# Pre-norm block: head-axis attention, then SwiGLU with NF4-rounded weights

A Trainium2 kernel in Tile, and a series of changes to it. Each change is traced through the code, then its result is given.

The kernel normalizes each token, then runs three sweeps of eight iterations (Q, K, V), each sweep forming its projection with the seven products of a Winograd scheme on TensorE. Attention over the heads of each token and the residual follow as generators that are stepped by `part()` inside later iterations; DRAM tiles such as `qD`, `pD`, `xd` and `x1d` carry data between phases. Meanwhile the generator `background` rounds the feed-forward weights to NF4 on ScalarE and VectorE, and `flush` steps `finish`, which transposes each result on TensorE and stores it in `wd`. The last phase computes SwiGLU mostly in the same scheme and `down` adds its projection to `x1d` group by group, the last group into the output. TensorE runs in code order under `manual_schedule`; all other order comes from the tracked reads and writes of tiles and from the slots of each tag.

## The inputs

The reference program's inputs, by name, type and shape:

~~~text
L0_attn_hidden_states: float32 [1, 2048, 1024]
L0_attn_wq: float32 [1024, 1024]
L0_attn_bq: float32 [1024]
L0_attn_wk: float32 [1024, 1024]
L0_attn_bk: float32 [1024]
L0_attn_wv: float32 [1024, 1024]
L0_attn_bv: float32 [1024]
L0_attn_wl: float32 [1024, 1024]
L0_attn_bl: float32 [1024]
L0_ffn_w1: float32 [2752, 1024]
L0_ffn_w2: float32 [2752, 1024]
L0_ffn_w3: float32 [1024, 2752]
~~~

## The kernel

This version passes the check below.

~~~python
import math
from contextlib import ExitStack
import numpy as np
import concourse.bass as bass
import concourse.tile as tile
from concourse import mybir
from concourse.bass import ts
from concourse.masks import make_identity
from concourse._compat import with_exitstack
FP = mybir.dt.float32
AF = mybir.ActivationFunctionType
ALU = mybir.AluOpType
AX = mybir.AxisListType
PSUM = bass.MemoryType.PSUM
P = 128
S = 2048
E = 1024
NH = 32
D = 32
F = 2752
EPS = 1e-5
BLOCK = 64
KC = E // P
NT = S // P
NFULL = F // P
HALF = F - NFULL * P
TB = 512
NTBP = S // (2 * TB)
RATE = 0.67
XOPS = ("B11", "B12", "B21", "B22", "T1", "T2", "T3", "T4")
GROUPS = [list(range(g, min(g + 4, NFULL + 1))) for g in range(0, NFULL + 1, 4)]
BIG = float(2.0**100)
NF4_CODE = np.array(
    [-1.0, -0.6961928009986877, -0.5250730514526367, -0.39491748809814453,
     -0.28444138169288635, -0.18477343022823334, -0.09105003625154495, 0.0,
     0.07958029955625534, 0.16093020141124725, 0.24611230194568634,
     0.33791524171829224, 0.44070982933044434, 0.5626170039176941,
     0.7229568362236023, 1.0],
    dtype=np.float32,
)
NF4_BOUNDS = (NF4_CODE[:-1] + NF4_CODE[1:]) * np.float32(0.5)
NNEG = 7
def above(b):
    return float(np.nextafter(b, np.float32(1)))
STEPS = [("<", above(NF4_BOUNDS[NNEG - 1]), -float(NF4_CODE[NNEG - 1]))]
STEPS += [("-", above(NF4_BOUNDS[i]), -float(NF4_CODE[i])) for i in range(NNEG - 2, 0, -1)]
STEPS += [("<", above(NF4_BOUNDS[0]), None), (">", float(NF4_BOUNDS[-1]), None)]
STEPS += [("+", float(NF4_BOUNDS[i]), float(NF4_CODE[i + 1])) for i in range(NNEG, 14)]
assert NF4_CODE[0] == -1 and NF4_CODE[-1] == 1 and len(STEPS) == 15
@with_exitstack
def preln_block_kernel(
    ctx: ExitStack,
    tc: tile.TileContext,
    x: bass.AP,
    wqT: bass.AP,
    wkT: bass.AP,
    wvT: bass.AP,
    qb: bass.AP,
    kb: bass.AP,
    vb: bass.AP,
    w1: bass.AP,
    w2: bass.AP,
    w3: bass.AP,
    out: bass.AP,
):
    nc = tc.nc
    xf = x.flatten_outer_dims()
    of = out.flatten_outer_dims()
    const = ctx.enter_context(tc.tile_pool(name="const", bufs=1))
    ident = const.tile([P, P], FP, name="ident")
    make_identity(nc, ident)
    eps = const.tile([P, 1], FP, name="eps")
    nc.gpsimd.memset(eps, EPS)
    mhalf = const.tile([P, 1], FP, name="mhalf")
    nc.gpsimd.memset(mhalf, -0.5)
    x1d = [tc.dram_tile([P, E], FP, name=f"x1d{i}") for i in range(NT)]
    xd = {
        (op, t): tc.dram_tile([P, 4, TB], FP, name=f"xd{op}_{t}")
        for op in XOPS
        for t in range(NTBP)
    }
    wd = {}
    dqp = ctx.enter_context(tc.tile_pool(name="dq", bufs=2))
    fs = ctx.enter_context(tc.tile_pool(name="fs", bufs=2))
    hook = {"scale": "ACT"}
    def mean_var(pool, src, dst):
        st = pool.tile([P, 2, 6], FP, tag="st", name="st")
        for j in range(2):
            nc.vector.bn_stats(st[:, j, :], src[:, ts(j, 512)])
        nc.vector.bn_aggr(dst, st.rearrange("p a b -> p (a b)"))
    def inv_std(dst, var):
        nc.gpsimd.tensor_tensor(dst, var, eps, ALU.add)
        nc.gpsimd.tensor_tensor(dst, dst, mhalf, ALU.pow)
    jobs = []
    for g in GROUPS:
        for c in g:
            jobs += [("1", c), ("2", c)] if c < NFULL else [("12", c)]
        jobs += [("3", c) for c in g]
    def load_w(kind, c):
        h0, hn = c * P, min(P, F - c * P)
        t = dqp.tile([P, E], FP, tag="wn", name="wn", bufs=3)
        if kind == "3":
            nc.sync.dma_start(
                t[:, : KC * hn].rearrange("p (k h) -> p k h", h=hn),
                w3[:, h0 : h0 + hn].rearrange("(k p) h -> p k h", p=P),
            )
        elif kind == "12":
            nc.sync.dma_start(t[:hn, :], w1[h0 : h0 + hn, :])
            nc.sync.dma_start(t[hn : 2 * hn, :], w2[h0 : h0 + hn, :])
        else:
            nc.sync.dma_start(t, (w1 if kind == "1" else w2)[h0 : h0 + hn, :])
        return t
    wops = {}
    def finish(kind, c, v):
        hn = min(P, F - c * P)
        q = hn if kind == "3" else P
        if kind != "2":
            wops["t"] = dqp.tile([P, 8, 4, P], FP, tag="wop", name="wop", bufs=1)
        o = wops["t"]
        first = 2 if kind == "2" else 0
        for half in range(2):
            pt = hook["psum"](half)
            for k in range(4):
                j = 4 * half + k
                nc.tensor.transpose(pt[:q, k, :], v[:, j * q : (j + 1) * q], ident)
            nc.scalar.copy(o[:q, first + half], pt[:q])
            yield
        if kind == "1":
            return
        if kind == "2":
            a11, a12, a21, a22, s1, s2, s3, s4 = (o[:, n] for n in range(8))
            nc.vector.tensor_tensor(s1, a21, a22, ALU.add)
            nc.vector.tensor_tensor(s2, s1, a11, ALU.subtract)
            nc.vector.tensor_tensor(s3, a11, a21, ALU.subtract)
            nc.vector.tensor_tensor(s4, a12, s2, ALU.subtract)
        n = 8 if kind == "2" else 2
        d = tc.dram_tile([q, n, 4, P], FP, name=f"wd{kind}_{c}")
        nc.sync.dma_start(d, o[:q, :n])
        wd[kind, c] = d
    pending, step = [], {}
    def flush(steps=3):
        for _ in range(steps):
            if pending and next(pending[0], flush) is flush:
                pending.pop(0)
    def scaled(dst, src, by, nb):
        for n in range(nb):
            nc.scalar.mul(dst[:, ts(n, BLOCK)], src[:, ts(n, BLOCK)], by[:, n : n + 1])
    def width(kind, c):
        return KC * min(P, F - c * P) if kind == "3" else E
    def absmax(kind, c, wn):
        w = width(kind, c)
        nb = w // BLOCK
        v = wn[:, :w]
        am = fs.tile([P, 16], FP, tag="am", name="am")
        rc = fs.tile([P, 16], FP, tag="rc", name="rc")[:, :nb]
        nc.vector.tensor_reduce(
            am[:, :nb],
            v.rearrange("p (b e) -> p b e", e=BLOCK),
            AX.X,
            ALU.max,
            apply_absolute_value=True,
        )
        nc.vector.scalar_tensor_tensor(rc, am[:, :nb], 0.0, am[:, :nb], ALU.is_equal, ALU.add)
        nc.vector.reciprocal(rc, rc)
        scaled(v, v, rc, nb)
        return am
    def background():
        ready = load_w(*jobs[0])
        ahead = load_w(*jobs[1])
        am = absmax(*jobs[0], ready)
        yield
        for n, (kind, c) in enumerate(jobs):
            wn, wa = ready, am
            ready = ahead
            if n + 2 < len(jobs):
                ahead = load_w(*jobs[n + 2])
            w = width(kind, c)
            v = wn[:, :w]
            r = dqp.tile([P, E], FP, tag="r", name="r", bufs=2)[:, :w]
            for i, (side, edge, code) in enumerate(STEPS):
                if i == 0:
                    nc.vector.tensor_scalar(r, v, edge, code, ALU.is_lt, ALU.mult)
                elif side == "<":
                    nc.vector.scalar_tensor_tensor(r, v, edge, r, ALU.is_lt, ALU.max)
                elif side == ">":
                    nc.vector.scalar_tensor_tensor(r, v, edge, r, ALU.is_gt, ALU.subtract)
                else:
                    t = dqp.tile([P, E], FP, tag="sg", name="sg")[:, :w]
                    by = BIG if side == "+" else -BIG
                    nc.scalar.activation(t, v, AF.Copy, bias=-edge * by, scale=by)
                    nc.vector.scalar_tensor_tensor(r, t, code, r, ALU.min, ALU.max)
                step["n"] = i
                yield
                if i == 9 and n + 1 < len(jobs):
                    am = absmax(*jobs[n + 1], ready)
                    yield
            if hook["scale"] == "ACT" or n % 2:
                scaled(r, r, wa, w // BLOCK)
            else:
                r3 = r.rearrange("p (b e) -> p b e", e=BLOCK)
                f = wa[:, : w // BLOCK].unsqueeze(2).to_broadcast([P, w // BLOCK, BLOCK])
                nc.vector.tensor_tensor(r3, r3, f, ALU.mult)
            pending.append(finish(kind, c, r))
            yield
    bg = background()
    def advance(n):
        for _ in range(n):
            next(bg, None)
    def until(kind, c):
        while (kind, c) not in wd:
            if pending:
                flush(1)
            else:
                next(bg)
    left, right = ExitStack(), ExitStack()
    wpool = ctx.enter_context(tc.tile_pool(name="op", bufs=1, side="left"))
    pair = left.enter_context(tc.tile_pool(name="pair", bufs=1, side="left"))
    ps_pj = left.enter_context(tc.tile_pool(name="ps_pj", bufs=1, space=PSUM, side="left"))
    small = right.enter_context(tc.tile_pool(name="small", bufs=2, side="right"))
    ctx.enter_context(tc.manual_schedule(engines={nc.tensor.engine}))
    NP = NT // 2
    SA11, SA12, SA22, S1, S2, S3, S4 = range(7)
    SA21 = -1
    qD = [tc.dram_tile([P, 32, NH], FP, name=f"qD{i}") for i in range(NT)]
    pD = [tc.dram_tile([P, 32, NH], FP, name=f"pD{i}") for i in range(NT)]
    opD = [tc.dram_tile([P, 7, 4, P], FP, name=f"opD{p}") for p in range(NP)]
    opV = [tc.dram_tile([P, 7, 4, P], FP, name=f"opV{p}") for p in range(NP)]
    given = {"q": wqT, "k": wkT, "v": wvT}
    wtD = {
        (m, n): tc.dram_tile([P, 4, TB], FP, name=f"wtD{m}{n}")
        for m in "kv"
        for n in range(1, 5)
    }
    hook["pool"] = (ps_pj, "x", 2)
    def bank(nm):
        pool, tag, bufs = hook["pool"]
        return pool.tile([P, TB], FP, tag=tag, name=nm, bufs=bufs)
    hook["psum"] = lambda half: bank("ptw").rearrange("p (k h) -> p k h", h=P)
    def block(m, k, n):
        return given[m][ts(k, 512), ts(n, 512)].rearrange("(k p) n -> p k n", p=P)
    W = {}
    def new_w(name):
        W[name] = wpool.tile([P, 4, TB], FP, tag=name, name=f"w{name}")
        return W[name]
    RAW = {"B11": (0, 0), "B21": (1, 0), "B22": (1, 1)}
    def load_W(m, name):
        src = block(m, *RAW[name]) if name in RAW else wtD[m, int(name[1])]
        nc.sync.dma_start(new_w(name), src)
    def load_bias(b, nm):
        t = wpool.tile([P, 32], FP, tag=nm, name=nm)
        for g in range(4):
            nc.scalar.dma_start(t[g * 32 : (g + 1) * 32, :], b)
        return t
    def normed(src, dst):
        mv = small.tile([P, 2], FP, tag="mv", name="mv")
        rs = small.tile([P, 1], FP, tag="rs", name="rs")
        mean_var(small, src, mv)
        inv_std(rs, mv[:, 1:2])
        nc.vector.tensor_scalar(dst, src, mv[:, 0:1], rs, ALU.subtract, ALU.mult)
        return dst
    def mm4(dst, w, xop, start, stop):
        for k in range(4):
            nc.tensor.matmul(
                dst,
                w[:, k, :],
                xop[:, k, :],
                start=start and k == 0,
                stop=stop and k == 3,
                skip_group_check=True,
            )
    def products(A, fill, used=lambda name: None, apart=None):
        def mul(dst, a, w, start, stop):
            mm4(dst, A[:, a], W[w], start, stop)
            used(w)
        def copied(nm, src):
            t = pair.tile([P, TB], FP, tag=nm, name=nm)
            nc.scalar.copy(t, src)
            return t
        z = ps_pj.tile([P, TB], FP, tag="z", name="z")
        mul(z, SA11, "B11", True, False)
        g0 = copied("g0", z)
        q = ps_pj.tile([P, TB], FP, tag="q", name="q")
        mul(q, S3, "T3", True, False)
        s7 = copied("s7", q)
        fill(7)
        mul(z, S2, "T2", False, False)
        u2 = copied("u2", z)
        fill(6)
        r = bank("r")
        mul(r, SA12, "B21", True, True)
        ce = pair.tile([P, E], FP, tag="C0", name="ce")
        co = pair.tile([P, E], FP, tag="C1", name="co")
        nc.vector.tensor_tensor(ce[:, 0:512], g0, r, ALU.add)
        fill(2)
        mul(z, S1, "T1", False, apart is not None)
        u4 = copied("u4", z)
        nc.vector.tensor_tensor(co[:, 512:], u4, s7, ALU.add)
        fill(5)
        if apart is None:
            mul(z, S4, "B22", False, True)
            nc.scalar.copy(ce[:, 512:], z)
        else:
            y = apart.tile([P, TB], FP, tag="y", name="y", bufs=1)
            mul(y, S4, "B22", True, True)
            nc.vector.tensor_tensor(ce[:, 512:], u4, y, ALU.add)
        fill(3)
        mul(q, SA22, "T4", False, True)
        nc.vector.tensor_tensor(co[:, 0:512], u2, q, ALU.add)
        fill(4)
        return ce, co
    def differences(t, a21):
        nc.vector.tensor_tensor(t[:, S1], a21, t[:, SA22], ALU.add)
        nc.vector.tensor_tensor(t[:, S2], t[:, S1], t[:, SA11], ALU.subtract)
        nc.vector.tensor_tensor(t[:, S3], t[:, SA11], a21, ALU.subtract)
        nc.vector.tensor_tensor(t[:, S4], t[:, SA12], t[:, S2], ALU.subtract)
    def qk_T(t, c, b):
        nc.vector.transpose(t, c.rearrange("p (h d) -> p h d", d=D))
        nc.vector.tensor_tensor(t, t, b.unsqueeze(2).to_broadcast([P, 32, 32]), ALU.add)
    def v_T(t, c, b):
        nc.vector.transpose(
            t.rearrange("p m d -> p d m"), c.rearrange("p (t d) -> p d t", d=D)
        )
        nc.vector.tensor_tensor(t, t, b.unsqueeze(1).to_broadcast([P, 32, 32]), ALU.add)
    def scores(at, qd, kd, part):
        for s in range(16 * part, 16 * part + 16):
            c, s4 = s % 4, s // 4
            for g in range(4):
                r = slice(g * 32, (g + 1) * 32)
                nc.tensor.matmul(
                    at[c * 32 : (c + 1) * 32, g, s4 * 32 : (s4 + 1) * 32],
                    qd[r, :, s],
                    kd[r, :, s],
                    start=True,
                    stop=True,
                )
    def context(at, prT, vd, part):
        for s4 in range(4 * part, 4 * part + 4):
            for g in range(4):
                m = 8 * g + s4
                for c in range(4):
                    r = slice(c * 32, (c + 1) * 32)
                    nc.tensor.matmul(
                        at[g * 32 : (g + 1) * 32, c, s4 * 32 : (s4 + 1) * 32],
                        prT[r, m, :],
                        vd[r, m, :],
                        start=True,
                        stop=True,
                    )
    sweep = ExitStack()
    work = sweep.enter_context(tc.tile_pool(name="workq", bufs=1, side="right"))
    ps_t = sweep.enter_context(tc.tile_pool(name="ps_t", bufs=3, space=PSUM, side="right"))
    xt = {}
    def load_x(i):
        xt[i] = work.tile([P, E], FP, tag="x", name="xt", bufs=2)
        nc.sync.dma_start(xt[i], xf[ts(i, P), :])
    def normed_x(i):
        return normed(xt.pop(i), work.tile([P, E], FP, tag="xn", name="xn", bufs=2))
    class Inputs:
        def __init__(self, p):
            self.p = p
            self.xn = [normed_x(2 * p + j) for j in range(2)]
            self.A = pair.tile([P, 7, 4, P], FP, tag="A", name="A", bufs=2)
            self.V = work.tile([P, 7, 4, P], FP, tag="AV", name="AV")
            self.a21 = work.tile([P, 4, P], FP, tag="A21", name="A21")
            self.v21 = work.tile([P, 4, P], FP, tag="V21", name="V21")
        def transposes(self, j):
            for half in range(2):
                pt = ps_t.tile([P, 4, P], FP, tag="pt", name="pt")
                for k in range(4):
                    nc.tensor.transpose(pt[:, k, :], self.xn[j][:, ts(4 * half + k, P)], ident)
                n = (SA11, SA12, SA21, SA22)[2 * j + half]
                a, v = (self.a21, self.v21) if n == SA21 else (self.A[:, n], self.V[:, n])
                nc.scalar.copy(a, pt)
                nc.scalar.copy(
                    v.rearrange("p k (c m) -> p k c m", c=4),
                    pt.rearrange("p k (m c) -> p k c m", c=4),
                )
        def finished(self):
            differences(self.A, self.a21)
            nc.sync.dma_start(opD[self.p], self.A)
        def finished_v(self):
            differences(self.V, self.v21)
            nc.sync.dma_start(opV[self.p], self.V)
    load_x(0)
    load_x(1)
    load_W("q", "B11")
    load_W("q", "B22")
    nc.sync.dma_start(new_w("T1"), block("q", 0, 1))
    load_W("q", "B21")
    qb_sb, kb_sb, vb_sb = (load_bias(b, nm) for b, nm in ((qb, "qb"), (kb, "kb"), (vb, "vb")))
    warm = ps_t.tile([P, 4, P], FP, tag="pt", name="warm")
    for _ in range(16):
        nc.tensor.transpose(warm[:, 0, :], ident, ident)
    nxt = Inputs(0)
    nxt.transposes(0)
    nxt.transposes(1)
    nxt.finished()
    b12 = W["T1"]
    nc.vector.tensor_tensor(new_w("T3"), W["B22"], b12, ALU.subtract)
    nc.vector.tensor_tensor(b12, b12, W["B11"], ALU.subtract)
    nc.vector.tensor_tensor(new_w("T2"), W["B22"], b12, ALU.subtract)
    nc.vector.tensor_tensor(new_w("T4"), W["B21"], W["T2"], ALU.subtract)
    def weight_chunk(m, k):
        b = {}
        for nm in ("B11", "B12", "B21", "B22"):
            b[nm] = work.tile([P, TB], FP, tag=f"c{nm}", name=f"c{nm}")
            nc.sync.dma_start(b[nm], block(m, int(nm[1]) - 1, int(nm[2]) - 1)[:, k, :])
        t3 = work.tile([P, TB], FP, tag="cT3", name="cT3")
        nc.vector.tensor_tensor(t3, b["B22"], b["B12"], ALU.subtract)
        nc.vector.tensor_tensor(b["B12"], b["B12"], b["B11"], ALU.subtract)
        nc.vector.tensor_tensor(b["B22"], b["B22"], b["B12"], ALU.subtract)
        nc.vector.tensor_tensor(b["B21"], b["B21"], b["B22"], ALU.subtract)
        for n, t in ((1, b["B12"]), (2, b["B22"]), (3, t3), (4, b["B21"])):
            nc.sync.dma_start(wtD[m, n][:, k, :], t)
    def next_W(m):
        return lambda name: load_W(m, name)
    def load_A(src, p):
        t = pair.tile([P, 7, 4, P], FP, tag="A", name="A", bufs=2)
        nc.sync.dma_start(t, src[p])
        return t
    for p in range(NP):
        more = p + 1 < NP
        now = nxt
        if more:
            load_x(2 * p + 2)
            load_x(2 * p + 3)
            nxt = Inputs(p + 1)
        def fill(n):
            if n in (7, 3):
                flush(1)
            if n == 5 and more:
                nxt.transposes(0)
                nxt.transposes(1)
            advance(0 if n == 5 else 1)
        cs = products(now.A, fill, (lambda name: None) if more else next_W("k"), ps_t)
        flush(1)
        if more:
            nxt.finished()
        for j in range(2):
            t = work.tile([P, 32, NH], FP, tag="qd", name="qd", bufs=2)
            qk_T(t, cs[j], qb_sb)
            nc.sync.dma_start(qD[2 * p + j], t)
        now.finished_v()
        weight_chunk("kv"[p // 4], p % 4)
        advance(2)
        if p == NP - 2:
            first = load_A(opD, 0)
    sweep.close()
    sweep, sweep_at = ExitStack(), ExitStack()
    work = sweep.enter_context(
        tc.tile_pool(name="workk", bufs=1, side="right", reuse_waits="tile")
    )
    ps_at = sweep_at.enter_context(
        tc.tile_pool(name="ps_at", bufs=1, space=PSUM, side="right", reuse_waits="tile")
    )
    def softmax_T(at):
        sc = at[:, :, 0:256].rearrange("p g (s t) -> p g s t", t=NH)
        mx = small.tile([P, 4, 8], FP, tag="mx", name="mx")
        nc.vector.tensor_reduce(mx, sc, AX.X, ALU.max)
        pr = work.tile([P, 32, NH], FP, tag="pr", name="pr")
        nc.vector.tensor_tensor(
            pr.rearrange("p (g s) t -> p g s t", g=4),
            sc,
            mx.unsqueeze(3).to_broadcast([P, 4, 8, NH]),
            ALU.subtract,
        )
        nc.scalar.activation(pr, pr, AF.Exp, scale=1.0 / math.sqrt(D))
        sm = small.tile([P, 32], FP, tag="sm", name="sm")
        nc.vector.tensor_reduce(sm, pr, AX.X, ALU.add)
        nc.vector.reciprocal(sm, sm)
        nc.vector.tensor_tensor(pr, pr, sm.unsqueeze(2).to_broadcast([P, 32, NH]), ALU.mult)
        prT = work.tile([P, 32, NH], FP, tag="prT", name="prT", bufs=2)
        nc.vector.transpose(prT, pr)
        return prT
    def attend(i, qd, kd):
        at = ps_at.tile([P, 4, 512], FP, tag="at", name="sc")
        scores(at, qd, kd, 0)
        yield
        scores(at, qd, kd, 1)
        nc.sync.dma_start(pD[i], softmax_T(at))
        yield
    parts = []
    def part():
        if parts:
            next(parts[0])
            left_over[0] -= 1
            if left_over[0] == 0:
                parts.pop(0)
                left_over[0] = 2
    left_over = [2]
    def load_tiles(src, p, tag, bufs):
        ts_ = []
        for j in range(2):
            t = work.tile([P, 32, NH], FP, tag=tag, name=tag, bufs=bufs)
            nc.sync.dma_start(t, src[2 * p + j])
            ts_.append(t)
        return ts_
    A = first
    for p in range(NP):
        nextA = load_A(opD, p + 1) if p + 1 < NP else load_A(opV, 0)
        qd = load_tiles(qD, p, "ql", 3)
        def fill(n):
            if n in (7, 2, 5, 4):
                part()
            advance(1)
            if n in (3, 5):
                flush(1)
        cs = products(A, fill, (lambda name: None) if p + 1 < NP else next_W("v"))
        flush(1)
        for j in range(2):
            t = work.tile([P, 32, NH], FP, tag="kd", name="kd", bufs=3)
            qk_T(t, cs[j], kb_sb)
            parts.append(attend(2 * p + j, qd[j], t))
        advance(2)
        A = nextA
    def load_x1(i):
        x1 = work.tile([P, E], FP, tag="x1", name="x1", bufs=3)
        nc.sync.dma_start(x1, xf[ts(i, P), :])
        return x1
    def residual(i, at, x1):
        cx = work.tile([P, E], FP, tag="cx", name="cx")
        nc.vector.transpose(
            cx.rearrange("p (h d) -> p d h", d=D),
            at[:, :, 0:256].rearrange("p c (s d) -> p d s c", d=D),
        )
        nc.vector.tensor_tensor(x1, x1, cx, ALU.add)
        nc.sync.dma_start(x1d[i], x1)
        return normed(x1, x1)
    ops = {}
    def load_op(name, tbp):
        tag = "T1" if name == "B12" else name
        t = wpool.tile([P, 4, TB], FP, tag=tag, name=f"x{name}")
        nc.sync.dma_start(t, xd[name, tbp])
        ops[tag] = (name, tbp, t)
    def next_op(name):
        if name in ("B11", "B21", "T1", "B22"):
            load_op("B12" if name == "T1" else name, 0)
    x1n = {}
    def gather(i, prT, vd):
        x1 = load_x1(i)
        at = ps_at.tile([P, 4, 512], FP, tag="at", name="cx")
        context(at, prT, vd, 0)
        yield
        context(at, prT, vd, 1)
        x1n[i] = residual(i, at, x1)
        yield
    even = {}
    def keep_T(i, x1n):
        t = work.tile([P, 2, 4, P], FP, tag=f"xT{i % 2}", name="xT")
        for half in range(2):
            pt = bank("pt").rearrange("p (k t) -> p k t", t=P)
            for k in range(4):
                nc.tensor.transpose(pt[:, k, :], x1n[:, ts(4 * half + k, P)], ident)
            nc.scalar.copy(t[:, half], pt)
        cols = ts(i // 2 % 4, P)
        tbp = i // 8
        names = ("B11", "B21") if i % 2 == 0 else ("B12", "B22")
        for n in range(2):
            nc.sync.dma_start(xd[names[n], tbp][:, :, cols], t[:, n])
        if i % 2 == 0:
            even["t"] = t
            return
        b11, b21 = even["t"][:, 0], even["t"][:, 1]
        b12, b22 = t[:, 0], t[:, 1]
        u = {}
        for n in range(4):
            u[n + 1] = work.tile([P, 4, P], FP, tag="xU", name="xU", bufs=2)
            y, z = ((b12, b11), (b22, u.get(1)), (b22, b12), (b21, u.get(2)))[n]
            nc.vector.tensor_tensor(u[n + 1], y, z, ALU.subtract)
            nc.sync.dma_start(xd[f"T{n + 1}", tbp][:, :, cols], u[n + 1])
    for p in range(NP):
        if p + 1 < NP:
            nextA = load_A(opV, p + 1)
        else:
            until("2", 0)
            nextA = work.tile([P, 4, 4, P], FP, tag="w0", name="w0")
            nc.sync.dma_start(nextA, wd["2", 0][:, 0:4])
        i = 2 * p - 4
        def fill(n):
            if n in (7, 2, 5, 4) and (p, n) != (1, 7):
                part()
            advance(2 if n == 6 else 1)
            if n in (7, 4):
                flush(1)
            if n == 5 and i in x1n:
                keep_T(i, x1n.pop(i))
            if n == 3:
                if p == 0:
                    part()
                elif i + 1 in x1n:
                    keep_T(i + 1, x1n.pop(i + 1))
        cs = products(A, fill, (lambda name: None) if p + 1 < NP else next_op)
        flush(1)
        if p == 0:
            sweep.close()
            sweep = ExitStack()
            work = sweep.enter_context(
                tc.tile_pool(name="workv", bufs=1, side="right", reuse_waits="tile")
            )
        pl = load_tiles(pD, p, "pl", 3)
        for j in range(2):
            t = work.tile([P, 32, D], FP, tag="vd", name="vd", bufs=3)
            v_T(t, cs[j], vb_sb)
            parts.append(gather(2 * p + j, pl[j], t))
        advance(2)
        A = nextA
    hook["scale"] = "DVE"
    left.close()
    wT = ctx.enter_context(tc.tile_pool(name="wT", bufs=2, side="left", reuse_waits="tile"))
    h0p = ctx.enter_context(tc.tile_pool(name="h0p", bufs=1, side="left", reuse_waits="tile"))
    ps_z = ctx.enter_context(
        tc.tile_pool(name="ps_z", bufs=2, space=PSUM, side="left", reuse_waits="tile")
    )
    def op(name, tbp):
        tag = "T1" if name == "B12" else name
        if ops.get(tag, (None, None))[:2] != (name, tbp):
            load_op(name, tbp)
        return ops[tag][2]
    def load_w12(c):
        until("2", c)
        t = wT.tile([P, 7, 4, P], FP, tag="w12", name="w12")
        nc.sync.dma_start(t[:, 0:2], wd["2", c][:, 0:2])
        nc.sync.dma_start(t[:, 2:7], wd["2", c][:, 3:8])
        return t
    def load_w3(c):
        until("3", c)
        t = w3p.tile([P, E], FP, tag="w3", name="w3")
        src = wd["3", c].rearrange("p a k d -> p (a k d)")
        for r in (ts(0, HALF), ts(1, HALF)) if c == NFULL else (slice(0, P),):
            nc.sync.dma_start(t[r, :], src)
        return t
    owed = 0.0
    def spent(us):
        nonlocal owed
        owed += us * RATE
        n = int(owed)
        owed -= n
        if step["n"] in range(5, 15):
            flush(1)
        advance(n)
    def new_h():
        return hp.tile([P, TB], FP, tag="h", name="h", bufs=10)
    def plain_block(w, tbp):
        hs = []
        for j in range(2):
            zs = []
            for m in range(2):
                z = ps_z.tile([P, TB], FP, tag="z", name="z")
                mm4(z, w[:, 2 * m], op(f"B1{j + 1}", tbp), True, False)
                yield
                mm4(z, w[:, 2 * m + 1], op(f"B2{j + 1}", tbp), False, True)
                zs.append(z)
                if not (j and m):
                    yield
            h = h0p.tile([P, TB], FP, tag=f"h{j}", name="h")
            nc.scalar.activation(h, zs[0], AF.Silu)
            nc.vector.tensor_tensor(h, h, zs[1], ALU.mult)
            hs.append(h)
        yield hs
    tail = ExitStack()
    ps_tail = tail.enter_context(
        tc.tile_pool(name="ps_tail", bufs=2, space=PSUM, side="left", reuse_waits="tile")
    )
    hook["pool"] = (ps_tail, "pj", 2)
    plain = plain_block(A, 0)
    i = NT - 4
    next(plain)
    next(plain)
    part()
    next(plain)
    keep_T(i, x1n.pop(i))
    part()
    advance(2)
    flush()
    next(plain)
    part()
    advance(1)
    next(plain)
    keep_T(i + 1, x1n.pop(i + 1))
    part()
    next(plain)
    part()
    next(plain)
    keep_T(i + 2, x1n.pop(i + 2))
    hs = {0: next(plain)}
    keep_T(i + 3, x1n.pop(i + 3))
    sweep.close()
    sweep_at.close()
    right.close()
    tail.close()
    hp = ctx.enter_context(tc.tile_pool(name="hp", bufs=1, side="left", reuse_waits="tile"))
    w3p = ctx.enter_context(tc.tile_pool(name="w3p", bufs=5, side="left", reuse_waits="tile"))
    accp = ctx.enter_context(tc.tile_pool(name="accp", bufs=3, side="left", reuse_waits="tile"))
    ps_q = ctx.enter_context(
        tc.tile_pool(name="ps_q", bufs=2, space=PSUM, side="left", reuse_waits="tile")
    )
    ps_r = ctx.enter_context(
        tc.tile_pool(name="ps_r", bufs=1, space=PSUM, side="left", reuse_waits="tile")
    )
    ps_tr = ctx.enter_context(
        tc.tile_pool(name="ps_tr", bufs=1, space=PSUM, side="left", reuse_waits="tile")
    )
    ps_po = ctx.enter_context(
        tc.tile_pool(name="ps_po", bufs=2, space=PSUM, side="left", reuse_waits="tile")
    )
    hook["psum"] = lambda half: ps_tr.tile([P, 4, P], FP, tag="tr", name="ptw")
    class Unit:
        A = {1: 0, 2: 1, 3: 6, 4: 2, 5: 3, 6: 4, 7: 5}
        B = {1: "B11", 2: "B21", 3: "B22", 4: "T4", 5: "T1", 6: "T2", 7: "T3"}
        def __init__(self, c, tbp):
            self.c, self.tbp = c, tbp
            self.w = load_w12(c)
        def mul(self, n, dst, start, stop):
            mm4(dst, self.w[:, self.A[n]], op(self.B[n], self.tbp), start, stop)
            spent(3.43)
        def first(self):
            self.z = ps_z.tile([P, TB], FP, tag="z", name="z")
            self.mul(1, self.z, True, False)
            self.g0 = hp.tile([P, TB], FP, tag="g0", name="g0", bufs=2)
            nc.scalar.copy(self.g0, self.z)
        def middle(self):
            q = self.q = ps_q.tile([P, TB], FP, tag="q", name="q")
            self.mul(7, q, True, False)
            self.mul(6, self.z, False, False)
            u2 = self.u2 = hp.tile([P, TB], FP, tag="u2", name="u2", bufs=2)
            nc.scalar.copy(u2, self.z)
            r = ps_r.tile([P, TB], FP, tag="r", name="rr")
            self.mul(2, r, True, True)
            nc.vector.tensor_tensor(self.g0, self.g0, r, ALU.add)
            nc.scalar.activation(self.g0, self.g0, AF.Silu)
            self.mul(5, self.z, False, False)
            u4 = hp.tile([P, TB], FP, tag="u4", name="u4")
            nc.scalar.copy(u4, self.z)
            self.h = [new_h(), new_h()]
            nc.vector.tensor_tensor(self.h[1], u4, q, ALU.add)
        def last(self):
            self.mul(3, self.z, False, True)
            si = hp.tile([P, TB], FP, tag="si", name="si")
            nc.scalar.activation(si, self.z, AF.Silu)
            nc.vector.tensor_tensor(self.h[1], self.h[1], si, ALU.mult)
            self.mul(4, self.q, False, True)
            nc.vector.tensor_tensor(self.h[0], self.u2, self.q, ALU.add)
            nc.vector.tensor_tensor(self.h[0], self.h[0], self.g0, ALU.mult)
            return self.h
    class Half:
        def __init__(self, tbp):
            until("12", NFULL)
            self.tbp = tbp
            self.w = wT.tile([P, 7, 4, P], FP, tag="w12", name="w12h")
            nc.sync.dma_start(self.w[:, 0:2], wd["12", NFULL])
            self.si = hp.tile([P, TB], FP, tag="si", name="si")
            self.h = new_h()
        def part(self, j):
            z = ps_z.tile([P, TB], FP, tag="z", name="z")
            mm4(z, self.w[:, 0], op(f"B1{j + 1}", self.tbp), True, False)
            mm4(z, self.w[:, 1], op(f"B2{j + 1}", self.tbp), False, True)
            r = ts(j, HALF)
            nc.scalar.activation(self.si[r, :], z[:HALF, :], AF.Silu)
            nc.vector.tensor_tensor(self.h[r, :], self.si[r, :], z[HALF:, :], ALU.mult)
            spent(6.87)
    def new_po(last):
        if last:
            sums.append(sums.pop(0))
        pool, tag = sums[-1] if last else (ps_po, "po")
        return pool.tile([P, TB], FP, tag=tag, name="po")
    sums = [(ps_po, "po"), (ps_po, "po"), (ps_q, "q"), (ps_q, "q"), (ps_r, "r")]
    w3T = {}
    def down(g, tbp, hs):
        full = [c for c in g if c < NFULL]
        last = g is GROUPS[-1]
        for q in range(4):
            at = []
            for j in (1, 0):
                i = 8 * tbp + 2 * q + j
                a = accp.tile([P, E], FP, tag="acc", name="acc")
                if last:
                    nc.sync.dma_start(a, x1d[i])
                at.append((i, j, a))
            for n in range(2):
                pos = []
                for i, j, a in at:
                    po = new_po(last)
                    for c in full:
                        nc.tensor.matmul(
                            po,
                            hs[c][j][:, ts(q, P)],
                            w3T[c][:, ts(n, 512)],
                            start=(c == g[0]),
                            stop=(c == g[-1]),
                            skip_group_check=True,
                        )
                    pos.append(po)
                if g[-1] == NFULL:
                    for (i, j, a), po in zip(at, pos):
                        r = ts(j, HALF)
                        nc.tensor.matmul(
                            po,
                            hs[NFULL][r, ts(q, P)],
                            w3T[NFULL][r, ts(n, 512)],
                            start=False,
                            stop=True,
                            skip_group_check=True,
                        )
                for (i, j, a), po in zip(at, pos):
                    if last:
                        nc.vector.tensor_tensor(a[:, ts(n, 512)], a[:, ts(n, 512)], po, ALU.add)
                    else:
                        nc.scalar.copy(a[:, ts(n, 512)], po)
                spent(1.7 * len(full))
            for i, j, a in at:
                if last:
                    nc.sync.dma_start(of[ts(i, P), :], a)
                else:
                    nc.gpsimd.dma_start(x1d[i], a, accum_op=ALU.add)
    def ask_w3(g):
        for c in g:
            if c not in w3T:
                w3T[c] = load_w3(c)
    passes = []
    for n, g in enumerate(GROUPS):
        for tbp in (0, 1) if n % 2 == 0 else (1, 0):
            passes.append((g, tbp))
    units = [(c, tbp) for g, tbp in passes for c in g if 0 < c < NFULL or tbp == 1 and c == 0]
    now = Unit(*units.pop(0))
    now.first()
    for g, tbp in passes:
        half = None
        while now is not None and now.tbp == tbp and now.c in g:
            unit = now
            unit.middle()
            if unit.c == min(g[-1], NFULL - 1):
                for c in [c for c in w3T if c not in g]:
                    del w3T[c]
                ask_w3(g)
            if g[-1] == NFULL and unit.c == NFULL - 1:
                half = Half(tbp)
                half.part(0)
                hs[unit.c] = unit.last()
                half.part(1)
                hs[NFULL] = half.h
                now = None
            if units:
                now = Unit(*units.pop(0))
                now.first()
            if half is None:
                hs[unit.c] = unit.last()
        down(g, tbp, hs)
        hs = {}
_OUTS = [((1, S, E), "float32")]
def kernel(**inputs):
    import numpy as _np
    import concourse.bacc as _bacc
    import concourse.tile as _tile
    from concourse import mybir as _mybir
    from concourse.bass_utils import run_bass_kernel_spmd as _run
    a = {k: _np.asarray(v) for k, v in inputs.items()}
    given = {
        "x": a["L0_attn_hidden_states"],
        "wqT": a["L0_attn_wq"].T,
        "wkT": a["L0_attn_wk"].T,
        "wvT": a["L0_attn_wv"].T,
        "qb": a["L0_attn_bq"].reshape(NH, D).T,
        "kb": a["L0_attn_bk"].reshape(NH, D).T,
        "vb": a["L0_attn_bv"].reshape(NH, D),
        "w1": a["L0_ffn_w1"],
        "w2": a["L0_ffn_w2"],
        "w3": a["L0_ffn_w3"],
    }
    nc = _bacc.Bacc("TRN2", target_bir_lowering=False, num_devices=1)
    arrays, args = {}, []
    for name, v in given.items():
        v = _np.ascontiguousarray(v)
        arrays[f"in_{name}_dram"] = v
        args.append(nc.dram_tensor(f"in_{name}_dram", v.shape, _mybir.dt.from_np(v.dtype), kind="ExternalInput").ap())
    for i, (shape, dtype) in enumerate(_OUTS):
        dt = _mybir.dt.from_np(_np.dtype(dtype))
        args.append(nc.dram_tensor(f"out_{i}_dram", shape, dt, kind="ExternalOutput").ap())
    with _tile.TileContext(nc) as tc:
        preln_block_kernel(tc, *args)
    r = _run(nc, [arrays], core_ids=[0])
    got = tuple(r.results[0][f"out_{i}_dram"] for i in range(len(_OUTS)))
    return got[0]
~~~

## The check

Each version is built for the chip and then run in the instruction-level simulator with its race detector on. The run must end, and the outputs must be finite and agree with the reference within bounds. A version can fail by a data race (a PSUM bank conflict among them), a semaphore race, a deadlock, NaN or inf, wrong values, a read of memory that it has not written, or a refusal by the build. The simulator fills memory that was never written with NaN and refuses most reads of bytes that still belong to an earlier tile. Tile gives a tile its slot at its first write; tiles of one tag take their slots in the order in which the code first writes them, while other ready work may be reordered; a deadlock over slots is found when the kernel is built.

## Change 1, to the kernel above

~~~diff
--- before.py
+++ after.py
@@ -602,7 +602,7 @@
             t = work.tile([P, 32, D], FP, tag="vd", name="vd", bufs=3)
             v_T(t, cs[j], vb_sb)
             parts.append(gather(2 * p + j, pl[j], t))
-        advance(2)
+        advance(3)
         A = nextA
     hook["scale"] = "DVE"
     left.close()
@@ -773,8 +773,7 @@
             for j in (1, 0):
                 i = 8 * tbp + 2 * q + j
                 a = accp.tile([P, E], FP, tag="acc", name="acc")
-                if last:
-                    nc.sync.dma_start(a, x1d[i])
+                nc.sync.dma_start(a, x1d[i])
                 at.append((i, j, a))
             for n in range(2):
                 pos = []
@@ -802,16 +801,10 @@
                             skip_group_check=True,
                         )
                 for (i, j, a), po in zip(at, pos):
-                    if last:
-                        nc.vector.tensor_tensor(a[:, ts(n, 512)], a[:, ts(n, 512)], po, ALU.add)
-                    else:
-                        nc.scalar.copy(a[:, ts(n, 512)], po)
+                    nc.vector.tensor_tensor(a[:, ts(n, 512)], a[:, ts(n, 512)], po, ALU.add)
                 spent(1.7 * len(full))
             for i, j, a in at:
-                if last:
-                    nc.sync.dma_start(of[ts(i, P), :], a)
-                else:
-                    nc.gpsimd.dma_start(x1d[i], a, accum_op=ALU.add)
+                nc.sync.dma_start(of[ts(i, P), :] if last else x1d[i], a)
     def ask_w3(g):
         for c in g:
             if c not in w3T:
~~~

The change lengthens the background advance at the end of each V-sweep iteration and makes `down` load `x1d[i]`, add on VectorE and store back, in place of the accumulating DMA. Two things are to be checked: whether every load of `x1d[i]` into `acc` follows the previous group's store of that tile, and whether `pending` is flushed often enough for the two `r` slots under `advance(3)`.

The tiles `x1d[i]` come from `tc.dram_tile`, so each DMA on one is tracked. `residual` stores each once. `down` then runs over six groups, and the two passes of a group visit all 16 values of `i = 8 * tbp + 2 * q + j` once. In a visit the load fills `a`, two VectorE adds update its halves, and the store reads it. The next group's load of that `i` stands later in the code, so it waits on the store's completion semaphore, which the Trainium skill's "DMA: Bandwidth & Descriptors" demands of a dependent DMA. With three `acc` slots a load waits for earlier stores, fed by earlier matmuls.

Each job but the last yields 17 times: 15 steps, one after `absmax` at `i == 9`, one after `pending.append`. Its `finish` takes three flush steps. A V iteration advances 7 in `fill` and 3 after it, and flushes at 7, at 4 and after `products`. Seventeen advances span more than one iteration, hence at least three flushes. In the sweep `pending` holds at most one job, and both transposing steps of an `r` precede the first write of the `r` two jobs later.

Verdict: it passes the check.

Result: the version passed the check.

## Change 2, on top of change 1

~~~diff
--- before.py
+++ after.py
@@ -279,6 +279,7 @@
         z = ps_pj.tile([P, TB], FP, tag="z", name="z")
         mul(z, SA11, "B11", True, False)
         g0 = copied("g0", z)
+        fill(1)
         q = ps_pj.tile([P, TB], FP, tag="q", name="q")
         mul(q, S3, "T3", True, False)
         s7 = copied("s7", q)
@@ -292,17 +293,13 @@
         co = pair.tile([P, E], FP, tag="C1", name="co")
         nc.vector.tensor_tensor(ce[:, 0:512], g0, r, ALU.add)
         fill(2)
-        mul(z, S1, "T1", False, apart is not None)
+        mul(z, S1, "T1", False, True)
         u4 = copied("u4", z)
         nc.vector.tensor_tensor(co[:, 512:], u4, s7, ALU.add)
         fill(5)
-        if apart is None:
-            mul(z, S4, "B22", False, True)
-            nc.scalar.copy(ce[:, 512:], z)
-        else:
-            y = apart.tile([P, TB], FP, tag="y", name="y", bufs=1)
-            mul(y, S4, "B22", True, True)
-            nc.vector.tensor_tensor(ce[:, 512:], u4, y, ALU.add)
+        r = bank("r3")
+        mul(r, S4, "B22", True, True)
+        nc.vector.tensor_tensor(ce[:, 512:], u4, r, ALU.add)
         fill(3)
         mul(q, SA22, "T4", False, True)
         nc.vector.tensor_tensor(co[:, 0:512], u2, q, ALU.add)
@@ -314,12 +311,16 @@
         nc.vector.tensor_tensor(t[:, S3], t[:, SA11], a21, ALU.subtract)
         nc.vector.tensor_tensor(t[:, S4], t[:, SA12], t[:, S2], ALU.subtract)
     def qk_T(t, c, b):
-        nc.vector.transpose(t, c.rearrange("p (h d) -> p h d", d=D))
-        nc.vector.tensor_tensor(t, t, b.unsqueeze(2).to_broadcast([P, 32, 32]), ALU.add)
+        nc.vector.transpose(
+            t.rearrange("p s h -> p h s"), c.rearrange("p (h d) -> p h d", d=D)
+        )
+        add_bias(t, b)
     def v_T(t, c, b):
         nc.vector.transpose(
             t.rearrange("p m d -> p d m"), c.rearrange("p (t d) -> p d t", d=D)
         )
+        add_bias(t, b)
+    def add_bias(t, b):
         nc.vector.tensor_tensor(t, t, b.unsqueeze(1).to_broadcast([P, 32, 32]), ALU.add)
     def scores(at, qd, kd, part):
         for s in range(16 * part, 16 * part + 16):
@@ -328,8 +329,8 @@
                 r = slice(g * 32, (g + 1) * 32)
                 nc.tensor.matmul(
                     at[c * 32 : (c + 1) * 32, g, s4 * 32 : (s4 + 1) * 32],
-                    qd[r, :, s],
-                    kd[r, :, s],
+                    qd[r, s, :],
+                    kd[r, s, :],
                     start=True,
                     stop=True,
                 )
@@ -348,7 +349,7 @@
                     )
     sweep = ExitStack()
     work = sweep.enter_context(tc.tile_pool(name="workq", bufs=1, side="right"))
-    ps_t = sweep.enter_context(tc.tile_pool(name="ps_t", bufs=3, space=PSUM, side="right"))
+    ps_t = sweep.enter_context(tc.tile_pool(name="ps_t", bufs=4, space=PSUM, side="right"))
     xt = {}
     def load_x(i):
         xt[i] = work.tile([P, E], FP, tag="x", name="xt", bufs=2)
@@ -426,13 +427,13 @@
             load_x(2 * p + 3)
             nxt = Inputs(p + 1)
         def fill(n):
-            if n in (7, 3):
+            if n in (1, 6):
                 flush(1)
             if n == 5 and more:
                 nxt.transposes(0)
                 nxt.transposes(1)
             advance(0 if n == 5 else 1)
-        cs = products(now.A, fill, (lambda name: None) if more else next_W("k"), ps_t)
+        cs = products(now.A, fill, (lambda name: None) if more else next_W("k"))
         flush(1)
         if more:
             nxt.finished()
@@ -503,7 +504,7 @@
             if n in (7, 2, 5, 4):
                 part()
             advance(1)
-            if n in (3, 5):
+            if n in (1, 6):
                 flush(1)
         cs = products(A, fill, (lambda name: None) if p + 1 < NP else next_W("v"))
         flush(1)
~~~

The change adds `fill(1)`, computes the `B22` product in its own `bank`, stores transposed Q and K as `[s, h]`, gives `ps_t` four buffers and moves flush points. Two things are to be checked: whether `r`, `ptw` and `r3` can share the two `x` banks in PE program order, with all pools within eight banks, and whether `qk_T`, `add_bias` and `scores` agree on the `[s, h]` layout.

`ps_pj` holds `z`, `q` and two `x` banks, four in all; `ps_t` now holds only `pt`, four more, so eight are taken. TensorE first writes the `x` tiles in code order: in a Q iteration a `ptw`, where a flush transposes, at fill 1 and at fill 6, then `r`, then `r3`, then perhaps a `ptw` after `products`. In the V sweep `keep_T` adds `pt` tiles, read by ScalarE copies. `ptw` is read by a ScalarE copy into the `wop` tile, `r` by an add with `g0`, and `r3` by an add with `u4`; `g0` and `u4` are copies of `z` after `B11` and `T1`. Every reader needs only TensorE work that stands earlier, so each bank is released before the next tile blocks on it. Each iteration still makes three flush steps against 8, 9 or 11 advances, and a job takes 17.

`qk_T` writes through "p s h -> p h s", so `t[32g+d, s, h]` holds `c[32g+s, 32h+d]`. `qb` and `kb` arrive as [D, NH] in each 32-partition group, and `add_bias` broadcasts them with `unsqueeze(1)` over `s`. `scores` reads `qd[r, s, :]` and `kd[r, s, :]`, 32 `d` by 32 heads of one token. `qD` is stored and loaded whole.

Verdict: it passes the check.

Result: the version passed the check.

## Change 3, on top of change 2

~~~diff
--- before.py
+++ after.py
@@ -40,13 +40,10 @@
 )
 NF4_BOUNDS = (NF4_CODE[:-1] + NF4_CODE[1:]) * np.float32(0.5)
 NNEG = 7
-def above(b):
-    return float(np.nextafter(b, np.float32(1)))
-STEPS = [("<", above(NF4_BOUNDS[NNEG - 1]), -float(NF4_CODE[NNEG - 1]))]
-STEPS += [("-", above(NF4_BOUNDS[i]), -float(NF4_CODE[i])) for i in range(NNEG - 2, 0, -1)]
-STEPS += [("<", above(NF4_BOUNDS[0]), None), (">", float(NF4_BOUNDS[-1]), None)]
-STEPS += [("+", float(NF4_BOUNDS[i]), float(NF4_CODE[i + 1])) for i in range(NNEG, 14)]
-assert NF4_CODE[0] == -1 and NF4_CODE[-1] == 1 and len(STEPS) == 15
+EDGES = [
+    -float(np.nextafter(b, np.float32(1)) if i < NNEG else b) * BIG
+    for i, b in enumerate(NF4_BOUNDS)
+]
 @with_exitstack
 def preln_block_kernel(
     ctx: ExitStack,
@@ -177,17 +174,13 @@
             w = width(kind, c)
             v = wn[:, :w]
             r = dqp.tile([P, E], FP, tag="r", name="r", bufs=2)[:, :w]
-            for i, (side, edge, code) in enumerate(STEPS):
+            for i in range(15):
+                t = dqp.tile([P, E], FP, tag="sg", name="sg")[:, :w]
+                nc.scalar.activation(t, v, AF.Copy, bias=EDGES[i], scale=BIG)
+                code = float(NF4_CODE[i + 1])
                 if i == 0:
-                    nc.vector.tensor_scalar(r, v, edge, code, ALU.is_lt, ALU.mult)
-                elif side == "<":
-                    nc.vector.scalar_tensor_tensor(r, v, edge, r, ALU.is_lt, ALU.max)
-                elif side == ">":
-                    nc.vector.scalar_tensor_tensor(r, v, edge, r, ALU.is_gt, ALU.subtract)
+                    nc.vector.tensor_scalar(r, t, code, -1.0, ALU.min, ALU.max)
                 else:
-                    t = dqp.tile([P, E], FP, tag="sg", name="sg")[:, :w]
-                    by = BIG if side == "+" else -BIG
-                    nc.scalar.activation(t, v, AF.Copy, bias=-edge * by, scale=by)
                     nc.vector.scalar_tensor_tensor(r, t, code, r, ALU.min, ALU.max)
                 step["n"] = i
                 yield
@@ -214,6 +207,7 @@
                 next(bg)
     left, right = ExitStack(), ExitStack()
     wpool = ctx.enter_context(tc.tile_pool(name="op", bufs=1, side="left"))
+    w0p = ctx.enter_context(tc.tile_pool(name="w0", bufs=1, side="left"))
     pair = left.enter_context(tc.tile_pool(name="pair", bufs=1, side="left"))
     ps_pj = left.enter_context(tc.tile_pool(name="ps_pj", bufs=1, space=PSUM, side="left"))
     small = right.enter_context(tc.tile_pool(name="small", bufs=2, side="right"))
@@ -268,7 +262,7 @@
                 stop=stop and k == 3,
                 skip_group_check=True,
             )
-    def products(A, fill, used=lambda name: None, apart=None):
+    def products(A, fill, used=lambda name: None):
         def mul(dst, a, w, start, stop):
             mm4(dst, A[:, a], W[w], start, stop)
             used(w)
@@ -574,22 +568,21 @@
             nextA = load_A(opV, p + 1)
         else:
             until("2", 0)
-            nextA = work.tile([P, 4, 4, P], FP, tag="w0", name="w0")
+            nextA = w0p.tile([P, 4, 4, P], FP, tag="w0", name="w0")
             nc.sync.dma_start(nextA, wd["2", 0][:, 0:4])
         i = 2 * p - 4
         def fill(n):
             if n in (7, 2, 5, 4) and (p, n) != (1, 7):
                 part()
-            advance(2 if n == 6 else 1)
-            if n in (7, 4):
+            advance(0 if n == 1 else 1)
+            if n in (1, 2):
                 flush(1)
-            if n == 5 and i in x1n:
+            if n == 7 and i in x1n:
                 keep_T(i, x1n.pop(i))
-            if n == 3:
-                if p == 0:
-                    part()
-                elif i + 1 in x1n:
-                    keep_T(i + 1, x1n.pop(i + 1))
+            if n == 3 and p == 0:
+                part()
+            if n == 4 and i + 1 in x1n:
+                keep_T(i + 1, x1n.pop(i + 1))
         cs = products(A, fill, (lambda name: None) if p + 1 < NP else next_op)
         flush(1)
         if p == 0:
~~~

The change rewrites quantization as fifteen ScalarE ramps from `EDGES`, moves `w0` into a pool kept to the end, and shifts the V sweep's flushes and `keep_T` calls. Two things are to be checked: whether the three `x1` slots suffice with `keep_T` at fills 7 and 4, and whether the SBUF pools of every phase fit beside `w0p`.

`products` now calls fills 1, 7, 6, 2, 5, 3, 4. In V iteration p, from p = 2 on, `part()` runs the second half of gather 2p-3 at fill 7, both halves of 2p-2 at fills 2 and 5, and the first half of 2p-1 at fill 4. A first half loads `x1`. The load of 2p-2 takes the slot of 2p-5, whose `keep_T` stood at fill 4 of iteration p-1. The load of 2p-1 takes the slot of 2p-4, whose `keep_T` stands at fill 7 of this iteration. Both releases stand before their loads in the code, so three slots hold 2p-3, 2p-2 and 2p-1.

`const`, `dq`, `fs` and `op` take 101.19 KiB and `w0p` 8. With `pair` (44) and `small` (0.75) that is 153.94, which leaves about 54 of the 208 KiB usable by the Trainium skill's "SBUF — State Buffer". `workq` needs 52, `workk` 36, and `workv` without `w0` 52. After `left.close()`, `wT` and `h0p` add 32 beside `workv`: 193.94. At the end `hp`, `w3p` and `accp` make 109.19 + 32 + 32 + 20 + 12 = 205.19.

Verdict: it passes the check.

Result: the version passed the check.

## Change 4, on top of change 2

~~~diff
--- before.py
+++ after.py
@@ -40,13 +40,10 @@
 )
 NF4_BOUNDS = (NF4_CODE[:-1] + NF4_CODE[1:]) * np.float32(0.5)
 NNEG = 7
-def above(b):
-    return float(np.nextafter(b, np.float32(1)))
-STEPS = [("<", above(NF4_BOUNDS[NNEG - 1]), -float(NF4_CODE[NNEG - 1]))]
-STEPS += [("-", above(NF4_BOUNDS[i]), -float(NF4_CODE[i])) for i in range(NNEG - 2, 0, -1)]
-STEPS += [("<", above(NF4_BOUNDS[0]), None), (">", float(NF4_BOUNDS[-1]), None)]
-STEPS += [("+", float(NF4_BOUNDS[i]), float(NF4_CODE[i + 1])) for i in range(NNEG, 14)]
-assert NF4_CODE[0] == -1 and NF4_CODE[-1] == 1 and len(STEPS) == 15
+EDGES = [
+    -float(np.nextafter(b, np.float32(1)) if i < NNEG else b) * BIG
+    for i, b in enumerate(NF4_BOUNDS)
+]
 @with_exitstack
 def preln_block_kernel(
     ctx: ExitStack,
@@ -177,17 +174,13 @@
             w = width(kind, c)
             v = wn[:, :w]
             r = dqp.tile([P, E], FP, tag="r", name="r", bufs=2)[:, :w]
-            for i, (side, edge, code) in enumerate(STEPS):
+            for i in range(15):
+                t = dqp.tile([P, E], FP, tag="sg", name="sg")[:, :w]
+                nc.scalar.activation(t, v, AF.Copy, bias=EDGES[i], scale=BIG)
+                code = float(NF4_CODE[i + 1])
                 if i == 0:
-                    nc.vector.tensor_scalar(r, v, edge, code, ALU.is_lt, ALU.mult)
-                elif side == "<":
-                    nc.vector.scalar_tensor_tensor(r, v, edge, r, ALU.is_lt, ALU.max)
-                elif side == ">":
-                    nc.vector.scalar_tensor_tensor(r, v, edge, r, ALU.is_gt, ALU.subtract)
+                    nc.vector.tensor_scalar(r, t, code, -1.0, ALU.min, ALU.max)
                 else:
-                    t = dqp.tile([P, E], FP, tag="sg", name="sg")[:, :w]
-                    by = BIG if side == "+" else -BIG
-                    nc.scalar.activation(t, v, AF.Copy, bias=-edge * by, scale=by)
                     nc.vector.scalar_tensor_tensor(r, t, code, r, ALU.min, ALU.max)
                 step["n"] = i
                 yield
@@ -214,6 +207,7 @@
                 next(bg)
     left, right = ExitStack(), ExitStack()
     wpool = ctx.enter_context(tc.tile_pool(name="op", bufs=1, side="left"))
+    w0p = ctx.enter_context(tc.tile_pool(name="w0", bufs=1, side="left"))
     pair = left.enter_context(tc.tile_pool(name="pair", bufs=1, side="left"))
     ps_pj = left.enter_context(tc.tile_pool(name="ps_pj", bufs=1, space=PSUM, side="left"))
     small = right.enter_context(tc.tile_pool(name="small", bufs=2, side="right"))
@@ -268,7 +262,7 @@
                 stop=stop and k == 3,
                 skip_group_check=True,
             )
-    def products(A, fill, used=lambda name: None, apart=None):
+    def products(A, fill, used=lambda name: None):
         def mul(dst, a, w, start, stop):
             mm4(dst, A[:, a], W[w], start, stop)
             used(w)
@@ -349,7 +343,7 @@
                     )
     sweep = ExitStack()
     work = sweep.enter_context(tc.tile_pool(name="workq", bufs=1, side="right"))
-    ps_t = sweep.enter_context(tc.tile_pool(name="ps_t", bufs=4, space=PSUM, side="right"))
+    ps_t = sweep.enter_context(tc.tile_pool(name="ps_t", bufs=3, space=PSUM, side="right"))
     xt = {}
     def load_x(i):
         xt[i] = work.tile([P, E], FP, tag="x", name="xt", bufs=2)
@@ -427,7 +421,7 @@
             load_x(2 * p + 3)
             nxt = Inputs(p + 1)
         def fill(n):
-            if n in (1, 6):
+            if n in (7, 3):
                 flush(1)
             if n == 5 and more:
                 nxt.transposes(0)
@@ -574,22 +568,21 @@
             nextA = load_A(opV, p + 1)
         else:
             until("2", 0)
-            nextA = work.tile([P, 4, 4, P], FP, tag="w0", name="w0")
+            nextA = w0p.tile([P, 4, 4, P], FP, tag="w0", name="w0")
             nc.sync.dma_start(nextA, wd["2", 0][:, 0:4])
         i = 2 * p - 4
         def fill(n):
             if n in (7, 2, 5, 4) and (p, n) != (1, 7):
                 part()
-            advance(2 if n == 6 else 1)
-            if n in (7, 4):
+            advance(0 if n == 1 else 1)
+            if n in (1, 2):
                 flush(1)
-            if n == 5 and i in x1n:
+            if n == 7 and i in x1n:
                 keep_T(i, x1n.pop(i))
-            if n == 3:
-                if p == 0:
-                    part()
-                elif i + 1 in x1n:
-                    keep_T(i + 1, x1n.pop(i + 1))
+            if n == 3 and p == 0:
+                part()
+            if n == 4 and i + 1 in x1n:
+                keep_T(i + 1, x1n.pop(i + 1))
         cs = products(A, fill, (lambda name: None) if p + 1 < NP else next_op)
         flush(1)
         if p == 0:
~~~

The change rewrites quantization as ScalarE ramps from `EDGES`, moves `w0` into `w0p`, shifts the V sweep's flushes and `keep_T` calls, and returns the Q sweep to three `ps_t` buffers with flushes at 7 and 3. Two things are to be checked: whether each `x1` slot is released by `keep_T` before a later `gather` needs it, and whether every phase's SBUF pools fit beside `w0p`.

An `x1` tile is written by the DMA in a gather's first half and last read by the transposes of `keep_T`. In V iteration p the fills run 1, 7, 6, 2, 5, 3, 4. Tile 2p-4, finished at fill 5 of iteration p-1, is transposed at fill 7; the next user of its slot, 2p-1, loads at fill 4 of the same iteration. Tile 2p-3, finished at fill 7, is transposed at fill 4; its slot's next user, 2p, loads at fill 2 of iteration p+1. Past the sweep, tile 14 follows `keep_T` of 11 and tile 15 follows `keep_T` of 12. Each release stands in the code before the load that needs it.

In SBUF, `const`, `dq`, `fs`, `op` and `w0p` come to 109.19 KiB of about 208. The sweeps add `pair` 44, `small` 0.75 and one of `workq` 52, `workk` 36 or `workv` 52, at most 205.94. The feed-forward phase adds `wT` 28, `h0p` 4, `hp` 32, `w3p` 20 and `accp` 12, or 205.19. `ps_t` with three `pt` banks and the four of `ps_pj` uses seven of eight.

Verdict: it passes the check.

Result: the version passed the check.

## Change 5, to the kernel above

~~~diff
--- before.py
+++ after.py
@@ -348,7 +348,7 @@
                     )
     sweep = ExitStack()
     work = sweep.enter_context(tc.tile_pool(name="workq", bufs=1, side="right"))
-    ps_t = sweep.enter_context(tc.tile_pool(name="ps_t", bufs=3, space=PSUM, side="right"))
+    ps_t = sweep.enter_context(tc.tile_pool(name="ps_t", bufs=4, space=PSUM, side="right"))
     xt = {}
     def load_x(i):
         xt[i] = work.tile([P, E], FP, tag="x", name="xt", bufs=2)
@@ -426,7 +426,7 @@
             load_x(2 * p + 3)
             nxt = Inputs(p + 1)
         def fill(n):
-            if n in (7, 3):
+            if n in (1, 6):
                 flush(1)
             if n == 5 and more:
                 nxt.transposes(0)
~~~

The change raises `ps_t` from three buffers to four and moves the Q sweep's flush points in `fill` from 7 and 3 to 1 and 6. Two things are to be checked: whether the `pt` and `y` tiles of `ps_t` fit together with `ps_pj` in the eight PSUM banks, and whether the flushes reached in the Q sweep keep `pending` within the two `r` slots.

`ps_pj` is open from before the Q sweep until `left.close()`. Its tags are `z` with one buffer, `q` with one, and `x` with two by `hook["pool"] = (ps_pj, "x", 2)`; each tile is [P, 512] in fp32, 2 KiB, one bank, so it takes four banks. `ps_t` is opened beside it with `bufs=4`. Its `pt` tiles, [P, 4, P] in fp32, are also one bank each and take four. The Q sweep still passes `ps_t` as `apart`, and `apart.tile([P, TB], FP, tag="y", name="y", bufs=1)` puts a second tag there, one more bank. `ps_t` therefore needs five, and 4 + 5 = 9 exceeds the eight banks per partition that the Trainium skill's "PSUM — Partial Sum Buffer" gives.

`products` calls fills 7, 6, 2, 5, 3 and 4, so of the points 1 and 6 only 6 is reached; with the flush after `products` an iteration makes two steps against seven advances. A job's 17 advances span two whole iterations, four steps, and `finish` needs three, so the `r` slots hold. The pool `ps_t` cannot be placed, and the build stops there.

Verdict: the build refuses it.

Result: the version was refused by the build.

~~~text
ValueError: Not enough space for pool "ps_t" with 10 kb per partition, max_allocated=0 in MemoryType.PSUM. There was 4 banks left
  Pool allocated at kernel.py:351
  line 879, in kernel: preln_block_kernel(tc, *args)
~~~
